# A change to a kernel

A Trainium2 kernel in raw Bass. Each change is traced through the code before it is run; then its result is given, and at the end why.

## The inputs

The reference program's inputs, by name, type and shape:

~~~text
L0_attn_x: float32 [8, 1024, 256]
L0_attn_Wq: float32 [256, 256]
L0_attn_bq: float32 [256]
L0_attn_Wk: float32 [256, 256]
L0_attn_bk: float32 [256]
L0_attn_Wv: float32 [256, 256]
L0_attn_bv: float32 [256]
L0_attn_Wo: float32 [256, 256]
L0_attn_bo: float32 [256]
L0_ffn_wqkv: float32 [2, 256, 1536]
L0_ffn_q_scale: float32 [2, 64]
L0_ffn_k_scale: float32 [2, 64]
L0_ffn_wo: float32 [2, 512, 256]
L0_ffn_ln_g: float32 [2, 256]
L0_ffn_ln_b: float32 [2, 256]
L0_ffn_w1: float32 [2, 256, 1364]
L0_ffn_b1: float32 [2, 1364]
L0_ffn_w2: float32 [2, 682, 256]
L0_ffn_b2: float32 [2, 256]
L0_c: float32 [8, 256]
L0_wmod: float32 [256, 1536]
~~~

## The kernel

This version passes the check below. Parts that the changes do not touch are left out, as marked.

~~~python
from contextlib import ExitStack
from functools import partial
import numpy as np
import concourse.bass as bass
from concourse import mybir
F32 = mybir.dt.float32
BF16 = mybir.dt.bfloat16
I32 = mybir.dt.int32
ALU = mybir.AluOpType
ACT = mybir.ActivationFunctionType
AX = mybir.AxisListType
P = 128
D = 256
KC = D // P
# ... lines 15 to 22 stand in the diff
LV = LD + 1
HID = 682
HC = -(-HID // P)
LAST = HID - (HC - 1) * P
WINDOW = 128
# ... lines 28 to 36 stand in the diff
def bank_turns():
    turn, count = {}, [0] * 4
    for key, bank in [(("A", k), b) for k, b in FILLS_A] + [((l, k), b) for l in range(DEPTH) for k, b in FILLS_L]:
        turn[key] = (bank, count[bank])
# ... lines 41 to 47 stand in the diff
    (0, "sim3"), (0, "exp3"), (0, "turn_p2"), (0, "weigh1"), (1, "gelu0"), (1, "widen2"), (1, "gelu1"), (1, "gelu2"),
    (0, "turn_p3"), (0, "weigh2"), (1, "narrow"), (0, "weigh3"), (1, "turn_x"), (1, "project_k"), (0, "turn_o"),
    (1, "project_q"), (0, "project_o"), (1, "rotate_q"), (1, "project_v")]
TO_ATTENTION = ("turn_x", "project_k", "project_q", "project_v")
# ... lines 52 to 65 stand in the diff
    for l in range(DEPTH):
        for a in range(STREAMS):
            if (a, l) == (0, 0):
                continue
            other, lo = 1 - a, l if a == 1 else l - 1
            for who, step in ATTEND_BESIDE_FFN:
# ... lines 72 to 75 left out
                elif lo + 1 < DEPTH:
                    order.append((other, step, lo + 1))
                if who == 1 and (other, lo) == (0, DEPTH - 1) and step in TO_LINEAR:
                    order.append((0, TO_LINEAR[step], 0))
# ... lines 80 to 86 stand in the diff
    STREAM_TILES = out.shape[1]
    ROUNDS = B // STREAMS
    TILES = STREAM_TILES // ROUNDS
    mod_dram = nc.dram_tensor("mod_rows", (B + STREAMS, 6 * D), F32, kind="Internal").ap()
    with ExitStack() as ctx:
        def sb(name, shape, dt=F32):
            return ctx.enter_context(nc.sbuf_tensor(name, shape, dt))
        def sem(name):
            return ctx.enter_context(nc.semaphore(name))
        def each(make, name, *a):
            return [make(f"{name}_{s}", *a) for s in range(STREAMS)]
# ... lines 98 to 103 left out
        BA = sb("BA", [P, 3 * D])
        BO = sb("BO", [P, D])
        B2 = sb("B2", [P, DEPTH * D])
        B1 = sb("B1", [P, DEPTH * 2 * HC])
        LN = sb("LN", [P, 2 * DEPTH * KC])
        ROT = sb("ROT", [P, DEPTH, TILES, 2, 2, LD])
        IDENT = sb("IDENT", [P, P])
# ... lines 111 to 124 stand in the diff
        kprev = each(sb, "kprev", [P, DEPTH, PAIRS, P])
        vprev = each(sb, "vprev", [P, DEPTH, LH, LV])
        st = each(sb, "st", [P, 2, 6])
        mv = each(sb, "mv", [P, 2])
        RS = sb("RS", [P, 4, 4 * LH + 2])
# ... lines 130 to 143 stand in the diff
            assert at + n <= SCRATCH
            names = " ".join("abcd"[:len(shape)])
            sizes = dict(zip("bcd", shape[1:]))
            return [t[:, at:at + n].rearrange(f"p ({names}) -> p {names}", **sizes) for t in scratch]
# ... lines 148 to 161 stand in the diff
        qk = carve(3072, 2, PAIRS, P)
        kT = carve(4608, PAIRS, P)
        pr = carve(0, 2, 4, WINDOW)
        pT = carve(1024, 2, 4, P)
# ... lines 166 to 170 left out
        bank = [[ctx.enter_context(nc.psum_tensor(f"bank_{s}_{b}", [P, 512], F32)) for b in range(4)]
                for s in range(STREAMS)]
        filled = [[sem(f"filled_{s}_{b}") for b in range(4)] for s in range(STREAMS)]
        drained = [[sem(f"drained_{s}_{b}") for b in range(4)] for s in range(STREAMS)]
        modulation_loaded, weights_loaded, rotary_loaded = sem("modulation_loaded"), sem("weights_loaded"), sem("rotary_loaded")
        silu_ready, gate_step, modrow_full, modrow_ready, mod_stored = (
            sem("silu_ready"), sem("gate_step"), sem("modrow_full"), sem("modrow_ready"), sem("mod_stored"))
# ... lines 178 to 186 stand in the diff
        squares_ready = each(sem, "squares_ready")
        q_ready, ksum_ready, knorm_ready, k_ready = (
            each(sem, "q_ready"), each(sem, "ksum_ready"), each(sem, "knorm_ready"), each(sem, "k_ready"))
        negmax_ready = each(sem, "negmax_ready")
        kv_moved = each(sem, "kv_moved")
        tail_read, tail_saved, shifted = each(sem, "tail_read"), each(sem, "tail_saved"), each(sem, "shifted")
# ... lines 193 to 198 stand in the diff
            b, turn = TURN[key]
            eng.wait_ge(drained[s][b], n[s] * FILLS[b] + (turn + AHEAD))
        def wait_filled(eng, s, n, key):
            b, turn = TURN[key]
            eng.wait_ge(filled[s][b], n[s] * FILLS[b] + (turn + 1))
        def wait_drained(eng, s, n, key):
            b, turn = TURN[key]
            eng.wait_ge(drained[s][b], n[s] * FILLS[b] + (turn + 1 + AHEAD))
        def fill(s, key):
            return filled[s][TURN[key][0]]
        def drain(s, key):
            return drained[s][TURN[key][0]]
# ... lines 211 to 217 stand in the diff
        modrow = scratch[0][0:B, 0:6 * D]
# ... lines 219 to 224 stand in the diff
            return eng.snap(reg, min_val=0, max_val=most)
        def run_passes(eng, one_pass, begin_batch=None):
            def place(j, i, last):
                n = j * TILES + i
# ... lines 229 to 238 left out
        def issue(order, steps):
            for s, step, l in order:
                if step in steps:
                    steps[step](s, l)
        block = ctx.enter_context(nc.Block())
        @block.sync
        def _(sp):
            count = [0]
            def load(dst, src):
                sp.dma_start(dst, src).then_inc(weights_loaded, 16)
                count[0] += 1
            sp.dma_start(crow.rearrange("p (c b) -> p c b", c=KC), cT.rearrange("(c p) b -> p c b", p=P)).then_inc(modulation_loaded, 16)
            for c in range(KC):
                sp.dma_start(WM[c], wmod[c * P:(c + 1) * P]).then_inc(modulation_loaded, 16)
            for s in range(STREAMS):
                sp.dma_start(xin[s][:], x[s, 0]).then_inc(xin_loaded[s], 16)
            load(IDENT[:], ident)
# ... lines 256 to 262 stand in the diff
            for l in range(DEPTH):
                load(WQKV[:, l], wqkv[l].rearrange("(c p) n -> p c n", p=P))
                load(WO[:, l], wo[l].rearrange("(c p) n -> p c n", p=P))
                load(W1[:, l], w1[l].rearrange("(c p) n -> p c n", p=P))
# ... lines 267 to 280 left out
            def one_pass(order, n, i, na, ja, next_batch):
# ... lines 282 to 284 left out
                def last_token(s, l):
                    if l == 0:
                        sp.wait_ge(tails_zeroed[s], ja[1] + 1)
# ... lines 288 to 308 left out
        def _(pe):
            def project(s, n, key, lhsT, rhs, cols, rows=P):
                wait_free(pe, s, n, key)
                for c in range(len(lhsT)):
                    mm = nc.tensor.matmul(held(s, key)[0:rows, 0:cols], lhsT[c], rhs[c],
                                          start=(c == 0), stop=(c == len(lhsT) - 1))
                mm.then_inc(fill(s, key), 1)
            def turn(s, n, key, blocks):
                wait_free(pe, s, n, key)
                for k, b in enumerate(blocks):
                    mm = nc.tensor.transpose(held(s, key)[:, k * P:(k + 1) * P], b, IDENT[:])
                mm.then_inc(fill(s, key), 1)
            def halves(t):
                return [t[:, c * P:(c + 1) * P] for c in range(KC)]
            pe.wait_ge(modulation_loaded, 48)
            pe.wait_ge(silu_ready, 1)
            for k in range(3):
                for c in range(KC):
                    mm = nc.tensor.matmul(bank[0][k][0:B, :], srow[:, c * B:(c + 1) * B], WM[c][:, k * 512:(k + 1) * 512],
                                          start=(c == 0), stop=(c == KC - 1))
                mm.then_inc(modrow_full, 1)
            pe.wait_ge(weights_loaded, 16 * WEIGHT_LOADS)
            pe.wait_ge(consts_ready, NCONST)
            pe.wait_ge(modrow_ready, 6)
            def one_pass(order, n, i, na, ja, next_batch):
                def a_turn_z(s, l):
                    pe.wait_ge(z_ready[s], na[s] * 3 + 1)
                    turn(s, na, ("A", "z"), halves(z[s]))
                def a_project(s, l):
                    wait_drained(pe, s, na, ("A", "z"))
# ... lines 339 to 387 stand in the diff
                        pe.wait_ge(xl_ready[s], n[s] + 1)
                    else:
                        wait_drained(pe, s, n, (l - 1, "w2"))
                    turn(s, n, (l, "x"), halves(xl[s]))
# ... lines 392 to 396 left out
                def turn_q(s, l):
                    pe.wait_ge(q_ready[s], n[s] * DEPTH + (l + 1))
                    turn(s, n, (l, "qT"), [qk[s][:, 0, p] for p in range(PAIRS)])
                def turn_k(s, l):
                    pe.wait_ge(k_ready[s], n[s] * DEPTH + (l + 1))
                    turn(s, n, (l, "kT"), [qk[s][:, 1, p] for p in range(PAIRS)])
                def sim(p, s, l):
                    if p == 0:
                        pe.wait_ge(kv_moved[s], n[s] * (2 * DEPTH) + (2 * l + AHEAD))
# ... lines 406 to 410 left out
                    for e in range(2):
                        for kb, keys in enumerate((kprev[s][:, l, p], kT[s][:, p])):
                            col = (2 * e + kb) * WINDOW
                            mm = nc.tensor.matmul(held(s, key)[:, col:col + WINDOW], qT[s][:, e, p], keys,
# ... lines 415 to 419 left out
                def weigh_v(p, s, l):
# ... lines 421 to 424 left out
                    for e in range(2):
                        h = 2 * p + e
                        col = (h % 4) * LV
                        for kb, values in enumerate((vprev[s][:, l, h], vw[s][:, h])):
                            mm = nc.tensor.matmul(held(s, key)[:, col:col + LV], pT[s][:, p % 2, 2 * e + kb], values,
# ... lines 430 to 436 left out
                def project_o(s, l):
                    wait_drained(pe, s, n, (l, "o"))
                    project(s, n, (l, "wo"), [oT[s][:, c] for c in range(INNER // P)], [WO[:, l, c] for c in range(INNER // P)], D)
                def turn_z(s, l):
                    pe.wait_ge(z_ready[s], n[s] * 3 + (2 + l))
                    turn(s, n, (l, "z"), halves(z[s]))
                def widen(m, s, l):
# ... lines 444 to 446 left out
                    for k in range(2):
                        rows = LAST if 2 * m + k == HC - 1 else P
                        for g in range(2):
                            at = g * HID + (2 * m + k) * P
                            for c in range(KC):
                                mm = nc.tensor.matmul(held(s, key)[0:rows, (2 * k + g) * P:(2 * k + g + 1) * P],
                                                      W1[:, l, c, at:at + rows], zT[s][:, c, 0:P],
                                                      start=(c == 0), stop=(c == KC - 1))
                    mm.then_inc(fill(s, key), 1)
                def narrow(s, l):
                    key = (l, "w2")
                    wait_free(pe, s, n, key)
                    for m in range(HC):
                        if m % 2 == 0:
                            wait_drained(pe, s, n, (l, f"ag{m // 2}"))
                        rows = LAST if m == HC - 1 else P
# ... lines 463 to 470 stand in the diff
                for p in range(PAIRS):
                    steps.update({f"sim{p}": partial(sim, p), f"turn_p{p}": partial(turn_p, p), f"weigh{p}": partial(weigh_v, p)})
                steps.update({f"widen{m}": partial(widen, m) for m in range(HC // 2)})
                issue(order, steps)
            run_passes(pe, one_pass)
        @block.scalar
        def _(act):
# ... lines 478 to 480 left out
            act.wait_ge(consts_ready, NCONST)
            act.wait_ge(mod_stored, 32)
            def copy(dst, src):
                return nc.scalar.activation(dst, src, ACT.Copy)
            def load_modulation(s, j):
                act.wait_ge(y_ready[s], j * TILES + AHEAD)
# ... lines 487 to 494 left out
            def one_pass(order, n, i, na, ja, next_batch):
                def affine_z(s, n, key, scale, bias):
                    wait_filled(act, s, n, key)
                    for c in range(KC):
                        ins = nc.scalar.activation(zT[s][:, c, 0:P], held(s, key)[:, c * P:(c + 1) * P], ACT.Identity,
                                                   scale=scale[c], bias=bias[c])
                    ins.then_inc(drain(s, key), 1)
                def a_h(s, l):
                    if s == 0 and next_batch:
                        load_modulation(s, ja[s])
                    act.wait_ge(mod_loaded[s], ja[s] * 32 + 32)
                    affine_z(s, na, ("A", "z"), [modT[s][:, KC + c:KC + c + 1] for c in range(KC)],
                             [modT[s][:, c:c + 1] for c in range(KC)])
# ... lines 508 to 525 stand in the diff
                    copy(zT[s][:, 1, 0:1], tailcol[s][:, l:l + 1]).then_inc(tail_used[s], 1)
                    copy(zT[s][:, 0, 0:P], held(s, key)[:, 0:P])
                    copy(zT[s][:, 1, 1:P + 1], held(s, key)[:, P:2 * P])
                    act.wait_ge(tail_used[s], n[s] * DEPTH + (l + 1))
                    copy(tailcol[s][:, l:l + 1], held(s, key)[:, 2 * P - 1:2 * P]).then_inc(drain(s, key), 1)
# ... lines 531 to 535 left out
                def keep_v(s, l):
                    wait_filled(act, s, n, (l, "v"))
                    act.wait_ge(kv_moved[s], n[s] * (2 * DEPTH) + (2 * l + AHEAD))
                    copy(vw[s][:, :, 0:LD], held(s, (l, "v"))[:].rearrange("p (h d) -> p h d", h=LH)).then_inc(drain(s, (l, "v")), 1)
                def turned(name, s, l):
                    dst = {"kT": kT, "o": oT}[name]
                    wait_filled(act, s, n, (l, name))
                    copy(dst[s].rearrange("p a t -> p (a t)"), held(s, (l, name))[:]).then_inc(drain(s, (l, name)), 1)
                def turned_q(s, l):
                    wait_filled(act, s, n, (l, "qT"))
                    for e in range(2):
                        rows = slice(e * LD, (e + 1) * LD)
                        ins = copy(qT[s][rows, e].rearrange("p a t -> p (a t)"), held(s, (l, "qT"))[rows])
                    ins.then_inc(drain(s, (l, "qT")), 1)
                def probs(p, s, l):
                    key = (l, f"sim{p}")
                    act.wait_ge(negmax_ready[s], n[s] * (PAIRS * DEPTH) + (PAIRS * l + p + 1))
                    for e in range(2):
                        h = 2 * p + e
                        ins = nc.scalar.activation(pr[s][:, p % 2, 2 * e:2 * e + 2].rearrange("p a t -> p (a t)"),
                                                   held(s, key)[:, e * 2 * WINDOW:(e + 1) * 2 * WINDOW], ACT.Exp,
                                                   scale=RS[:, 3, QCOL[s] + h:QCOL[s] + h + 1], bias=mx[s][:, 1, h:h + 1])
                    ins.then_inc(drain(s, key), 1)
                def turned_p(p, s, l):
                    key = (l, f"p{p}")
                    wait_filled(act, s, n, key)
                    copy(pT[s][:, p % 2].rearrange("p a t -> p (a t)"), held(s, key)[:]).then_inc(drain(s, key), 1)
# ... lines 563 to 566 left out
                def gelus(pair, s, l):
                    for m in (2 * pair, 2 * pair + 1):
                        key = (l, f"ag{m // 2}")
                        if m % 2 == 0:
                            wait_filled(act, s, n, key)
                        rows = LAST if m == HC - 1 else P
                        b = (l * 2 + 1) * HC + m
# ... lines 574 to 580 stand in the diff
                steps.update({f"exp{p}": partial(probs, p) for p in range(PAIRS)})
                steps.update({f"turn_p{p}": partial(turned_p, p) for p in range(PAIRS // 2)})
                steps.update({f"gelu{m}": partial(gelus, m) for m in range(HC // 2)})
                issue(order, steps)
            run_passes(act, one_pass, begin_batch)
        @block.vector
        def _(dve):
            V = nc.vector
            V.memset(ZERO[:], 0.0).then_inc(consts_ready, 1)
            for k, ahead in enumerate(given_ahead):
                V.memset(RS[:, 0, k:k + 1], 0.0).then_inc(ahead, AHEAD)
# ... lines 592 to 598 stand in the diff
                src = bank[0][k // 2][0:B, (k % 2) * D:(k % 2 + 1) * D]
                dst = modrow[:, k * D:(k + 1) * D]
                if k in (0, 3):
                    V.tensor_copy(dst, src).then_inc(modrow_ready, 1)
                elif k in (1, 4):
                    V.tensor_scalar(dst, src, 1.0, None, ALU.add).then_inc(modrow_ready, 1)
                else:
# ... lines 606 to 608 left out
                    V.tensor_scalar(modtmp[:, 0:D], src, 0.0, 2.0, ALU.is_ge, ALU.mult).then_inc(gate_step, 1)
                    V.tensor_scalar(modtmp[:, D:2 * D], src, -1.0, 0.25, ALU.mult, ALU.max).then_inc(gate_step, 1)
                    dve.wait_ge(gate_step, before + 2)
                    V.tensor_tensor(modtmp[:, D:2 * D], src, modtmp[:, D:2 * D], ALU.max).then_inc(gate_step, 1)
                    dve.wait_ge(gate_step, before + 3)
                    V.scalar_tensor_tensor(out=dst, in0=modtmp[:, 0:D], scalar=-1.0, in1=modtmp[:, D:2 * D],
                                           op0=ALU.add, op1=ALU.mult).then_inc(modrow_ready, 1)
# ... lines 616 to 622 stand in the diff
            ins.then_inc(consts_ready, 1)
# ... lines 624 to 630 stand in the diff
                    V.memset(tailrow[s][:], 0.0).then_inc(tails_zeroed[s], 1)
            def one_pass(order, n, i, na, ja, next_batch):
                links = [0 if order is FIRST else CHAIN_FIRST]
                def link(ins):
                    links[0] += 1
                    ins.then_inc(chain, 1)
                    dve.wait_ge(chain, n[0] * CHAIN + links[0])
# ... lines 638 to 640 left out
                def rsqrt(cols, ready=None):
                    first_guess(cols)
                    v, r, t = (RS[:, a, cols] for a in range(3))
                    for k in range(3):
                        link(V.tensor_tensor(t, r, r, ALU.mult))
                        link(V.scalar_tensor_tensor(out=t, in0=t, scalar=-0.5, in1=v, op0=ALU.mult, op1=ALU.mult))
                        ins = V.scalar_tensor_tensor(out=r, in0=t, scalar=1.5, in1=r, op0=ALU.add, op1=ALU.mult)
                        if ready and k == 2:
                            ins.then_inc(ready, 1)
                        else:
                            link(ins)
                def variance(s, parts, between=None):
                    for k, part in enumerate(parts):
                        if k == 1:
                            between()
                        ins = V.bn_stats(st[s][:, k], part)
# ... lines 657 to 660 left out
                def scaled(s, parts):
                    at = 0
                    for part in parts:
                        w = part.shape[1]
                        ins = V.tensor_scalar(z[s][:, at:at + w], part, mv[s][:, 0:1], RS[:, 1, LNCOL[s]:LNCOL[s] + 1],
# ... lines 666 to 668 left out
                def normalise(s, parts, between=None):
# ... lines 670 to 673 left out
                    for _ in range(3):
                        link(V.tensor_scalar(t, r, r, minus_half_v, ALU.mult, ALU.mult))
                        link(V.tensor_scalar(r, t, 1.5, r, ALU.add, ALU.mult))
# ... lines 677 to 683 stand in the diff
                    wait_filled(dve, s, na, ("A", "qk"))
                    V.tensor_tensor(qkb[s].rearrange("p h d -> p (h d)"), held(s, ("A", "qk"))[:], BA[:, 0:2 * D],
                                    ALU.add).then_inc(drain(s, ("A", "qk")), 1)
# ... lines 687 to 724 stand in the diff
                    dve.wait_ge(mod_loaded[s], ja[s] * 32 + 32)
                    V.tensor_tensor(branch[s][:, 0:D], held(s, key)[:, 0:D], BO[:], ALU.add).then_inc(drain(s, key), 1)
                    wait_drained(dve, s, na, key)
                    link(V.tensor_tensor(branch[s][:, 0:D], branch[s][:, 0:D], mod[s][:, 0:D], ALU.mult))
                    V.tensor_tensor(x1[s][:], branch[s][:, 0:D], xin[s][:], ALU.add).then_inc(x1_ready[s], 1)
                def modulate(s, l):
# ... lines 731 to 733 left out
                    V.tensor_tensor(xl[s][:], z[s][:], mod[s][:, D:2 * D], ALU.add).then_inc(xl_ready[s], 1)
                def rotate(q, s, l):
                    key = (l, "qk"[q])
                    got = held(s, key)[:]
# ... lines 738 to 741 left out
                    V.tensor_tensor(rot2[s][:, q].rearrange("p h (b d) -> p h b d", b=2),
                                    got.rearrange("p (h b d) -> p h b d", h=LH, b=2)[:, :, ::-1],
                                    factor[1].rearrange("p o (b d) -> p o b d", b=2).to_broadcast((P, LH, 2, LD // 2)),
                                    ALU.mult).then_inc(drain(s, key), 1)
                    if q == 0:
                        wait_drained(dve, s, n, key)
                        V.tensor_tensor(qk[s][:, 0].rearrange("p a t -> p (a t)"), rot1[s][:, 0].rearrange("p h d -> p (h d)"),
                                        rot2[s][:, 0].rearrange("p h d -> p (h d)"), ALU.add).then_inc(q_ready[s], 1)
# ... lines 750 to 789 left out
                    V.tensor_tensor(xl[s][:], xl[s][:], held(s, (l, "wo"))[:, 0:D], ALU.add).then_inc(drain(s, (l, "wo")), 1)
                def norm(s, l):
# ... lines 792 to 805 left out
                def gates(m, s, l):
                    key = (l, f"ag{m}")
                    dve.wait_ge(gelu_ready[s], n[s] * (HC * DEPTH) + (l * HC + 2 * m + 2))
                    for k in (2 * m, 2 * m + 1):
                        rows = LAST if k == HC - 1 else P
                        b = (l * 2) * HC + k
                        at = 2 * (k % 2) * P
                        ins = V.scalar_tensor_tensor(out=hid[s][0:rows, k], in0=held(s, key)[0:rows, at:at + P],
                                                     scalar=B1[0:rows, b:b + 1], in1=gl[s][0:rows, k],
                                                     op0=ALU.add, op1=ALU.mult)
                    ins.then_inc(drain(s, key), 1)
                def add_ffn(s, l):
                    wait_filled(dve, s, n, (l, "w2"))
                    dve.wait_ge(xb_ready[s], n[s] * DEPTH + (l + 1))
                    dve.wait_ge(tail_saved[s], n[s] * (16 * DEPTH) + (16 * (l + 1) + AHEAD))
                    V.tensor_tensor(xl[s][:], xb[s][:], held(s, (l, "w2"))[:, 0:D], ALU.add).then_inc(drain(s, (l, "w2")), 1)
                    if l == DEPTH - 1:
                        finish(s)
                def finish(s):
                    wait_drained(dve, s, n, (DEPTH - 1, "w2"))
                    dve.wait_ge(y_stored[s], n[s] * 16 + AHEAD)
                    link(V.tensor_tensor(y[s][:], xl[s][:], mod[s][:, 3 * D:], ALU.mult))
                    V.tensor_tensor(y[s][:], y[s][:], x1[s][:], ALU.add).then_inc(y_ready[s], 1)
# ... lines 829 to 835 stand in the diff
                         "project_o": add_attention, "norm": norm, "narrow": add_ffn}
                steps.update({f"sim{p}": partial(rowmax, p) for p in range(PAIRS)})
                steps.update({f"turn_p{p}": partial(turned_p, p) for p in range(PAIRS // 2, PAIRS)})
# ... lines 839 to 843 left out
        def _(pool):
            G = nc.gpsimd
            pool.wait_ge(consts_ready, NCONST)
            pool.wait_ge(rotary_loaded, 16 * DEPTH)
            pool.wait_ge(weights_loaded, 16 * WEIGHT_LOADS)
            for l in range(DEPTH):
                for q in range(2):
                    for f in range(2):
# ... lines 852 to 855 left out
                        G.tensor_tensor(fac, fac, sc.unsqueeze(1).to_broadcast((P, TILES, 2, LD // 2)), ALU.mult).then_inc(factors_ready, 1)
            def one_pass(order, n, i, na, ja, next_batch):
                def rotate_k(s, l):
                    wait_drained(pool, s, n, (l, "k"))
                    k = qk[s][:, 1].rearrange("p a t -> p (a t)")
                    G.tensor_tensor(k, rot1[s][:, 1].rearrange("p h d -> p (h d)"), rot2[s][:, 1].rearrange("p h d -> p (h d)"),
                                    ALU.add).then_inc(ksum_ready[s], 1)
# ... lines 863 to 865 left out
                    G.tensor_tensor(k, k, RS[:, 1, KCOL[s]:KCOL[s] + LH].unsqueeze(2).to_broadcast((P, LH, LD)), ALU.mult).then_inc(k_ready[s], 1)
                def move_kv(s, l):
                    wait_filled(pool, s, n, (l, "o1"))
                    G.tensor_tensor(kprev[s][:, l], kT[s][:], ZERO[:].unsqueeze(2).to_broadcast((P, PAIRS, P)),
                                    ALU.add).then_inc(kv_moved[s], 1)
                    G.tensor_scalar(vprev[s][:, l], vw[s][:], 1.0, 0.0, ALU.mult, ALU.add).then_inc(kv_moved[s], 1)
# ... lines 872 to 878 stand in the diff
    from concourse.bass_utils import run_bass_kernel_spmd
    def of(name):
        return np.ascontiguousarray(inputs[name])
    x = of("L0_attn_x")
    B, N, _ = x.shape
    R, T = B // STREAMS, N // P
# ... lines 885 to 893 left out
    scale = base[None, :] ** power[:, None]
# ... lines 895 to 901 left out
    blockdiag = np.zeros((P, KC, AG, AV), f4)
# ... lines 903 to 905 left out
    this = np.where(r[None, :] <= r[:, None], 0.0, MASKED)
# ... lines 907 to 932 left out
    got = run_bass_kernel_spmd(nc, [arrays], core_ids=[0]).results[0]["out_x"]
    return got.reshape(STREAMS, R, T, P, D).transpose(1, 0, 2, 3, 4).reshape(B, N, D)
~~~

## The check

Each version is built for the chip and then run in the instruction-level simulator with its race detector on. The run must end, and the outputs must be finite and agree with the reference within bounds. A version can fail by a data race, a semaphore race, a deadlock, NaN or inf, wrong values, a read of memory that it has not written, or a refusal by the build. The simulator fills memory that was never written with NaN and refuses most reads of bytes that still belong to an earlier tile.

## Change 1, to the kernel above

~~~diff
--- before.py
+++ after.py
@@ -15,8 +15,9 @@
 STREAMS = 2
 AH, AD = 16, 16
 AG = P // AD
-QUARTERS = 4
 AV = AD + 1
+ROWS = 32
+GROUPS = P // ROWS
 DEPTH, LH, LD = 2, 8, 64
 INNER = LH * LD
 PAIRS = LH // 2
@@ -28,9 +29,8 @@
 MASKED = -1e30
 EPS_LN, EPS_DEN = 1e-5, 1e-6
 MAGIC = float(0x5F3759DF)
-FILLS_A = [("z", 0), ("qk", 1), ("v", 2), ("phi", 3),
-           ("score0", 1), ("score1", 0), ("score2", 3), ("score3", 1), ("num", 2), ("kv", 0),
-           ("o", 3), ("wo", 1)]
+FILLS_A = [("z", 0), ("qk", 1), ("v", 2), ("cum", 0), ("k", 1), ("q", 3),
+           ("score0", 0), ("score1", 1), ("score2", 2), ("score3", 3), ("num", 0), ("kv", 1), ("wo", 2)]
 FILLS_L = [("x", 1), ("k", 3), ("q", 2), ("v", 0), ("kT", 0), ("qT", 1),
            ("sim0", 1), ("sim1", 2), ("p0", 0), ("sim2", 1), ("p1", 0), ("sim3", 2), ("p2", 0), ("o0", 3),
            ("p3", 0), ("o1", 3), ("o", 0), ("wo", 1), ("z", 2), ("ag0", 3), ("ag1", 0), ("ag2", 1), ("w2", 2)]
@@ -41,7 +41,7 @@
         count[bank] += 1
     return turn, count
 TURN, FILLS = bank_turns()
-STEPS_A = ["norm_a", "turn_z_a", "project_a", "turn_phi", "scores", "numerators", "turn_o_a", "out_a", "modulate"]
+STEPS_A = ["norm_a", "turn_z_a", "project_a", "cumulate", "turn_phi", "scores", "numerators", "out_a", "modulate"]
 ATTEND_BESIDE_FFN = [
     (0, "turn_k"), (0, "turn_q"), (1, "norm"), (0, "sim0"), (0, "sim1"), (1, "turn_z"), (0, "exp0"), (0, "exp1"),
     (1, "widen0"), (0, "turn_p0"), (0, "sim2"), (0, "exp2"), (0, "turn_p1"), (0, "weigh0"), (1, "widen1"),
@@ -52,14 +52,14 @@
 TO_LINEAR = {"widen1": "norm_a", "turn_x": "turn_z_a", "project_k": "project_a"}
 ATTEND_BESIDE_LINEAR = [
     (0, "turn_x"), (1, "norm_a"), (0, "project_k"), (0, "project_q"), (0, "rotate_q"), (1, "turn_z_a"),
-    (0, "project_v"), (1, "project_a"), (0, "turn_k"), (0, "turn_q"), (0, "sim0"), (0, "exp0"), (1, "turn_phi"),
+    (0, "project_v"), (1, "project_a"), (0, "turn_k"), (0, "turn_q"), (1, "cumulate"), (0, "sim0"), (0, "exp0"), (1, "turn_phi"),
     (0, "sim1"), (0, "exp1"), (0, "turn_p0"), (0, "sim2"), (0, "exp2"), (1, "scores"), (0, "turn_p1"), (0, "weigh0"),
-    (0, "sim3"), (0, "exp3"), (1, "numerators"), (1, "turn_o_a"), (0, "turn_p2"), (0, "weigh1"), (1, "out_a"),
+    (0, "sim3"), (0, "exp3"), (1, "numerators"), (0, "turn_p2"), (0, "weigh1"), (1, "out_a"),
     (0, "turn_p3"), (0, "weigh2"), (0, "weigh3"), (1, "modulate"), (0, "turn_o"), (0, "project_o"), (1, "turn_x"),
     (1, "project_k"), (1, "project_q"), (1, "rotate_q"), (1, "project_v")]
 LINEAR_BESIDE_FFN = [
-    (0, "turn_phi"), (1, "norm"), (0, "scores"), (0, "numerators"), (1, "turn_z"), (0, "turn_o_a"), (1, "widen0"),
-    (0, "out_a"), (1, "widen1"), (1, "gelu0"), (0, "modulate"), (1, "widen2"), (1, "gelu1"), (1, "gelu2"),
+    (0, "cumulate"), (1, "norm"), (0, "turn_phi"), (1, "turn_z"), (0, "scores"), (1, "widen0"), (0, "numerators"),
+    (1, "widen1"), (1, "gelu0"), (0, "out_a"), (1, "widen2"), (1, "gelu1"), (0, "modulate"), (1, "gelu2"),
     (1, "narrow")]
 def issue_order():
     order = [(s, step, 0) for s, step in ATTEND_BESIDE_LINEAR]
@@ -80,7 +80,7 @@
     return order + [(s, step, DEPTH - 1) for s, step in LINEAR_BESIDE_FFN]
 ORDER = issue_order()
 FIRST = [(0, step, 0) for step in STEPS_A]
-CHAIN_FIRST, CHAIN = 25, 191
+CHAIN_FIRST, CHAIN = 27, 195
 def adaln_block(nc, x, waT, woaT, ba, bo, wqkv, qs, ks, wo, ln_g, ln_b, w1, b1, w2, b2, cT, wmod,
                 rotary, ident, causal, blockdiag, window, out):
     B = cT.shape[1]
@@ -111,14 +111,16 @@
         IDENTB = sb("IDENTB", [P, P], BF16)
         CAUSAL = sb("CAUSAL", [P, P])
         ZERO = sb("ZERO", [P, 1])
-        BLOCKDIAG = sb("BLOCKDIAG", [P, AH * AV])
+        BLOCKDIAG = sb("BLOCKDIAG", [P, P])
+        PARITY = sb("PARITY", [P, 2])
         WINDOWB = sb("WINDOWB", [P, 2, 2 * 2 * WINDOW], BF16)
         xin = each(sb, "xin", [P, D])
         x1 = each(sb, "x1", [P, D])
         xl = each(sb, "xl", [P, D])
         mod = each(sb, "mod", [P, 4 * D])
         modT = each(sb, "modT", [P, 2 * KC])
-        state = each(sb, "state", [P, AH * AV])
+        state = each(sb, "state", [P, KC, P])
+        cum = each(sb, "cum", [P, D])
         tailcol = each(sb, "tailcol", [P, DEPTH])
         tailrow = each(sb, "tailrow", [1, DEPTH, P])
         qT = each(sb, "qT", [P, 2, PAIRS, P])
@@ -130,14 +132,14 @@
         KCOL, QCOL, LNCOL = (0, 3 * LH + 2), (LH, 2 * LH + 2), (2 * LH + 1, 2 * LH)
         z = each(sb, "z", [P, D])
         zT = each(sb, "zT", [P, KC, P + 1])
-        v1 = each(sb, "v1", [P, AH, AV])
+        vpad = each(sb, "vpad", [P, AH // 2, 2, 2 * AD])
         vw = each(sb, "vw", [P, LH, LV])
         mx = each(sb, "mx", [P, 2, LH])
         rd = each(sb, "rd", [P, 2, AH])
         xs2 = each(sb, "xs2", [P, P])
         spare = each(sb, "spare", [P, 1])
         y = each(sb, "y", [P, D])
-        SCRATCH = 5632
+        SCRATCH = 5120
         scratch = each(sb, "scratch", [P, SCRATCH])
         def carve(at, *shape):
             n = int(np.prod(shape))
@@ -148,14 +150,16 @@
         qkb = carve(0, 2 * AH, AD)
         ex = carve(512, 2 * AH, AD)
         below = carve(1024, 2 * AH, AD)
-        spreadq = carve(0, KC, AG, P)
-        t0 = carve(0, AH * AV)
-        branch = carve(512, D)
         phi = carve(2048, 2, D)
-        phiT = carve(2560, 2, KC, P)
-        sm = carve(3072, AH, P)
-        oa = carve(5120, AH, AD)
-        oaT = carve(5376, KC, P)
+        prod = carve(2560, AH, AD)
+        qn = carve(2816, AH, AD)
+        kphiT = carve(0, KC, P)
+        qphiT = carve(256, KC, P)
+        spreadq = carve(512, KC, 2, P)
+        oaT = carve(1024, KC, P)
+        t0 = carve(1280, KC, P)
+        branch = carve(1536, D)
+        sm = carve(3072, GROUPS, KC, 2, P)
         sq = carve(0, 2, LH, LD)
         rot1 = carve(1024, 2, LH, LD)
         rot2 = carve(2048, 2, LH, LD)
@@ -178,9 +182,9 @@
         consts_ready, factors_ready = sem("consts_ready"), sem("factors_ready")
         xin_loaded, mod_loaded, tails_zeroed, state_zeroed = (
             each(sem, "xin_loaded"), each(sem, "mod_loaded"), each(sem, "tails_zeroed"), each(sem, "state_zeroed"))
-        spread_by_scalar, spread_by_vector = each(sem, "spread_by_scalar"), each(sem, "spread_by_vector")
         chain = sem("vector_chain")
         z_ready = each(sem, "z_ready")
+        blockdiag_kept, qn_ready = sem("blockdiag_kept"), each(sem, "qn_ready")
         exp_ready, below_ready, phi_ready, state_ready, x1_ready, xl_ready, y_ready, y_stored = (
             each(sem, "exp_ready"), each(sem, "below_ready"), each(sem, "phi_ready"), each(sem, "state_ready"),
             each(sem, "x1_ready"), each(sem, "xl_ready"), each(sem, "y_ready"), each(sem, "y_stored"))
@@ -193,6 +197,8 @@
         tail_used = each(sem, "tail_used")
         gelu_ready = each(sem, "gelu_ready")
         xb_ready = each(sem, "xb_ready")
+        def values(s):
+            return vpad[s].rearrange("p g e (f d) -> p g (e f) d", d=AD)[:, :, 0:4:3]
         def held(s, key):
             return bank[s][TURN[key][0]]
         def wait_free(eng, s, n, key):
@@ -211,7 +217,7 @@
         AHEAD = 1
         given_ahead = [*drained[0], *drained[1], *state_ready, *kv_moved, *tail_saved, *y_ready, *y_stored]
         WEIGHT_LOADS = 8 + 5 * DEPTH + 5
-        NCONST = 12
+        NCONST = 14
         WM = [ROT[:, l].rearrange("p t q f d -> p (t q f d)")[:, 0:6 * D] for l in range(DEPTH)]
         crow = z[0][:, 0:KC * B]
         srow = z[1][:, 0:KC * B]
@@ -219,6 +225,7 @@
         modtmp = scratch[0][0:B, 6 * D:8 * D]
         scales = y[0][:, 0:DEPTH * 2 * LD].rearrange("p (l q d) -> p l q d", l=DEPTH, q=2)
         windowf = scratch[1][:, 0:2 * 4 * WINDOW]
+        blockdiagf = scratch[1][:, 2 * 4 * WINDOW:2 * 4 * WINDOW + AH * AV]
         def own(eng, value, most):
             reg = eng.alloc_register(f"own_{nc.next_id()}")
             eng.reg_mov(reg, value)
@@ -256,7 +263,7 @@
             load(WA[:], waT.rearrange("(c p) n -> p c n", p=P))
             load(BA[:], ba.partition_broadcast(P).rearrange("p o n -> p (o n)"))
             load(CAUSAL[:], causal)
-            load(BLOCKDIAG[:], blockdiag)
+            load(blockdiagf, blockdiag)
             load(WOA[:], woaT.rearrange("(c p) n -> p c n", p=P))
             load(BO[:], bo.partition_broadcast(P).rearrange("p o n -> p (o n)"))
             load(windowf, window)
@@ -339,49 +346,52 @@
                     h = [zT[s][:, c, 0:P] for c in range(KC)]
                     project(s, na, ("A", "qk"), h, [WA[:, c, 0:2 * D] for c in range(KC)], 2 * D)
                     project(s, na, ("A", "v"), h, [WA[:, c, 2 * D:] for c in range(KC)], D)
+                def a_cumulate(s, l):
+                    pe.wait_ge(phi_ready[s], na[s] + 1)
+                    pe.wait_ge(state_zeroed[s], ja[s] + 1)
+                    project(s, na, ("A", "cum"), [CAUSAL[:], IDENT[:, P - 1:P].to_broadcast((P, P))], [phi[s][:, 1], cum[s][:]], D)
+                    turn(s, na, ("A", "k"), halves(phi[s][:, 1]))
                 def a_turn_phi(s, l):
-                    pe.wait_ge(phi_ready[s], na[s] + 1)
-                    turn(s, na, ("A", "phi"), [phi[s][:, q, c * P:(c + 1) * P] for q in range(2) for c in range(KC)])
+                    pe.wait_ge(qn_ready[s], na[s] + 1)
+                    turn(s, na, ("A", "q"), halves(qn[s].rearrange("p h d -> p (h d)")))
                 def a_scores(s, l):
-                    wait_drained(pe, s, na, ("A", "phi"))
-                    for m in range(QUARTERS):
-                        key = ("A", f"score{m}")
-                        wait_free(pe, s, na, key)
-                        c, g = m // 2, m % 2 * (AG // 2)
-                        if c == 0:
-                            for who in (spread_by_scalar, spread_by_vector):
-                                pe.wait_ge(who[s], na[s] * 2 + (m % 2 + 1))
-                        nc.tensor.matmul(held(s, key)[:], phiT[s][:, 1, c], spreadq[s][:, c, g:g + AG // 2].rearrange("p g t -> p (g t)"),
-                                         start=True, stop=True).then_inc(fill(s, key), 1)
+                    wait_drained(pe, s, na, ("A", "k"))
+                    wait_drained(pe, s, na, ("A", "q"))
+                    for c in range(KC):
+                        for g in range(GROUPS):
+                            key = ("A", f"score{g}")
+                            if c == 0:
+                                wait_free(pe, s, na, key)
+                            rows = slice(g * ROWS, (g + 1) * ROWS)
+                            mm = nc.tensor.matmul(held(s, key)[:, c * 2 * P:(c + 1) * 2 * P], kphiT[s][rows, c],
+                                                  spreadq[s][rows, c].rearrange("p e t -> p (e t)"), start=True, stop=True)
+                            if c == KC - 1:
+                                mm.then_inc(fill(s, key), 1)
                 def a_numerators(s, l):
                     key = ("A", "num")
                     wait_free(pe, s, na, key)
                     pe.wait_ge(state_ready[s], na[s] + AHEAD)
-                    pe.wait_ge(state_zeroed[s], ja[s] + 1)
                     acc = held(s, key)
-                    w = AG * AV
                     for c in range(KC):
-                        nc.tensor.matmul(acc[:, c * w:(c + 1) * w], phiT[s][:, 0, c], state[s][:, c * w:(c + 1) * w],
+                        nc.tensor.matmul(acc[:, c * P:(c + 1) * P], state[s][:, c], qphiT[s][:, c],
                                          start=(c == 0), stop=False, skip_group_check=True)
-                    wait_drained(pe, s, na, ("A", "v"))
-                    for h in range(AH):
-                        if h % (AH // QUARTERS) == 0:
-                            wait_drained(pe, s, na, ("A", f"score{h // (AH // QUARTERS)}"))
-                        mm = nc.tensor.matmul(acc[:, h * AV:(h + 1) * AV], sm[s][:, h], v1[s][:, h],
-                                              start=False, stop=(h == AH - 1), skip_group_check=True)
+                    for g in range(GROUPS):
+                        wait_drained(pe, s, na, ("A", f"score{g}"))
+                    for c in range(KC):
+                        for e in range(2):
+                            for g in range(GROUPS):
+                                mm = nc.tensor.matmul(acc[g * ROWS:(g + 1) * ROWS, c * P:(c + 1) * P],
+                                                      vpad[s][:, c * GROUPS + g, e], sm[s][:, g, c, e],
+                                                      start=False, stop=(c == KC - 1 and e == 1), skip_group_check=True)
                     mm.then_inc(fill(s, key), 1)
                     key = ("A", "kv")
                     wait_free(pe, s, na, key)
                     for c in range(KC):
-                        mm = nc.tensor.matmul(held(s, key)[:, c * w:(c + 1) * w], phi[s][:, 1, c * P:(c + 1) * P],
-                                              v1[s][:, c * AG:(c + 1) * AG].rearrange("p h d -> p (h d)"), start=True, stop=True)
+                        mm = nc.tensor.matmul(held(s, key)[:, c * P:(c + 1) * P], phi[s][:, 1, c * P:(c + 1) * P],
+                                              values(s)[:, c * GROUPS:(c + 1) * GROUPS], start=True, stop=True)
                     mm.then_inc(fill(s, key), 1)
-                def a_turn_o(s, l):
+                def a_out(s, l):
                     wait_drained(pe, s, na, ("A", "num"))
-                    flat = oa[s].rearrange("p h d -> p (h d)")
-                    turn(s, na, ("A", "o"), halves(flat))
-                def a_out(s, l):
-                    wait_drained(pe, s, na, ("A", "o"))
                     project(s, na, ("A", "wo"), [oaT[s][:, c] for c in range(KC)], [WOA[:, c] for c in range(KC)], D)
                 def turn_x(s, l):
                     if l == 0:
@@ -463,8 +473,8 @@
                         mm = nc.tensor.matmul(held(s, key)[:, 0:D], hid[s][0:rows, m], W2[0:rows, l, m],
                                               start=(m == 0), stop=(m == HC - 1))
                     mm.then_inc(fill(s, key), 1)
-                steps = {"turn_z_a": a_turn_z, "project_a": a_project, "turn_phi": a_turn_phi, "scores": a_scores,
-                         "numerators": a_numerators, "turn_o_a": a_turn_o, "out_a": a_out,
+                steps = {"turn_z_a": a_turn_z, "project_a": a_project, "cumulate": a_cumulate, "turn_phi": a_turn_phi, "scores": a_scores,
+                         "numerators": a_numerators, "out_a": a_out,
                          "turn_x": turn_x, "turn_q": turn_q, "turn_k": turn_k, "turn_o": turn_o,
                          "project_o": project_o, "turn_z": turn_z, "narrow": narrow}
                 steps.update({f"project_{k}": partial(project_qkv, k) for k in "qkv"})
@@ -508,18 +518,19 @@
                 def a_exp(s, l):
                     act.wait_ge(below_ready[s], na[s] + 1)
                     nc.scalar.activation(ex[s][:], below[s][:], ACT.Exp).then_inc(exp_ready[s], 1)
-                def a_phiT(s, l):
-                    key = ("A", "phi")
+                def a_kphiT(s, l):
+                    wait_filled(act, s, na, ("A", "k"))
+                    copy(kphiT[s].rearrange("p c t -> p (c t)"), held(s, ("A", "k"))[:, 0:D]).then_inc(drain(s, ("A", "k")), 1)
+                def a_qphiT(s, l):
+                    key = ("A", "q")
                     wait_filled(act, s, na, key)
-                    copy(phiT[s].rearrange("p q c t -> p (q c t)"), held(s, key)[:]).then_inc(drain(s, key), 1)
-                    wait_drained(act, s, na, key)
-                    for g in range(0, AG, 2):
-                        ins = nc.scalar.activation(spreadq[s][:, :, g], phiT[s][:, 0], ACT.Copy, scale=BLOCKDIAG[:, g * AV:g * AV + 1])
-                        if g % (AG // 2) == AG // 2 - 2:
-                            ins.then_inc(spread_by_scalar[s], 1)
+                    got = held(s, key)[:, 0:D].rearrange("p (c t) -> p c t", c=KC)
+                    copy(qphiT[s][:], got)
+                    nc.scalar.activation(spreadq[s][:, :, 0], got, ACT.Copy, scale=PARITY[:, 0:1])
+                    nc.scalar.activation(spreadq[s][:, :, 1], got, ACT.Copy, scale=PARITY[:, 1:2]).then_inc(drain(s, key), 1)
                 def a_oT(s, l):
-                    wait_filled(act, s, na, ("A", "o"))
-                    copy(oaT[s].rearrange("p c t -> p (c t)"), held(s, ("A", "o"))[:, 0:D]).then_inc(drain(s, ("A", "o")), 1)
+                    wait_filled(act, s, na, ("A", "num"))
+                    copy(oaT[s].rearrange("p c t -> p (c t)"), held(s, ("A", "num"))[:, 0:D]).then_inc(drain(s, ("A", "num")), 1)
                 def shift_x(s, l):
                     key = (l, "x")
                     wait_filled(act, s, n, key)
@@ -574,7 +585,7 @@
                         at = (2 * (m % 2) + 1) * P
                         nc.scalar.activation(gl[s][0:rows, m], held(s, key)[0:rows, at:at + P], ACT.Gelu,
                                              bias=B1[0:rows, b:b + 1]).then_inc(gelu_ready[s], 1)
-                steps = {"turn_z_a": a_h, "project_a": a_exp, "turn_phi": a_phiT, "turn_o_a": a_oT,
+                steps = {"turn_z_a": a_h, "project_a": a_exp, "cumulate": a_kphiT, "turn_phi": a_qphiT, "numerators": a_oT,
                          "turn_x": shift_x, "project_q": partial(squares, 0), "project_k": partial(squares, 1),
                          "project_v": keep_v, "turn_q": turned_q, "turn_k": partial(turned, "kT"),
                          "turn_o": partial(turned, "o"), "turn_z": affine}
@@ -592,7 +603,7 @@
             for s in range(STREAMS):
                 V.memset(kprev[s][:], 0.0).then_inc(consts_ready, 1)
                 V.memset(vprev[s][:], 0.0).then_inc(consts_ready, 1)
-                V.memset(v1[s][:], 1.0).then_inc(consts_ready, 1)
+                V.memset(vpad[s][:], 0.0).then_inc(consts_ready, 1)
                 V.memset(vw[s][:], 1.0).then_inc(consts_ready, 1)
             dve.wait_ge(modrow_full, 3)
             for k in range(6):
@@ -616,7 +627,13 @@
             dve.wait_ge(weights_loaded, 16 * WEIGHT_LOADS)
             V.tensor_copy(IDENTB[:], IDENT[:]).then_inc(consts_ready, 1)
             V.tensor_copy(WINDOWB[:].rearrange("p f n -> p (f n)"), windowf).then_inc(consts_ready, 1)
-            dve.wait_ge(consts_ready, 11)
+            groups = blockdiagf[:, 0:AG * AV].rearrange("p (g v) -> p g v", g=AG)
+            V.tensor_copy(BLOCKDIAG[:].rearrange("p (g d) -> p g d", g=AG), groups[:, :, 0:AD]).then_inc(blockdiag_kept, 1)
+            dve.wait_ge(blockdiag_kept, 1)
+            for e in range(2):
+                V.tensor_reduce(PARITY[:, e:e + 1], BLOCKDIAG[:].rearrange("p (g e d) -> p e g d", e=2, d=AD)[:, e, :, 0],
+                                AX.X, ALU.add).then_inc(consts_ready, 1)
+            dve.wait_ge(consts_ready, 13)
             dve.wait_ge(mod_stored, 32)
             for s in range(STREAMS):
                 ins = V.memset(qT[s][:], 0.0)
@@ -624,7 +641,9 @@
             dve.wait_ge(factors_ready, 4 * DEPTH)
             dve.wait_ge(consts_ready, NCONST)
             def begin_batch(j):
-                V.memset(state[1][:], 0.0).then_inc(state_zeroed[1], 1)
+                dve.wait_ge(state_ready[1], j * TILES + AHEAD)
+                V.memset(state[1][:], 0.0)
+                V.memset(cum[1][:], 0.0).then_inc(state_zeroed[1], 1)
                 for s in range(STREAMS):
                     dve.wait_ge(tail_saved[s], j * (16 * DEPTH * TILES) + AHEAD)
                     V.memset(tailcol[s][:], 0.0)
@@ -677,7 +696,9 @@
                     return scaled(s, parts)
                 def a_norm(s, l):
                     if s == 0 and next_batch:
-                        V.memset(state[s][:], 0.0).then_inc(state_zeroed[s], 1)
+                        dve.wait_ge(state_ready[s], na[s] + AHEAD)
+                        V.memset(state[s][:], 0.0)
+                        V.memset(cum[s][:], 0.0).then_inc(state_zeroed[s], 1)
                     dve.wait_ge(xin_loaded[s], na[s] * 16 + 16)
                     normalise(s, [xin[s][:]]).then_inc(z_ready[s], 1)
                 def a_bias(s, l):
@@ -687,38 +708,34 @@
                     wait_drained(dve, s, na, ("A", "qk"))
                     V.tensor_scalar(below[s][:], qkb[s][:], 0.0, None, ALU.min).then_inc(below_ready[s], 1)
                     wait_filled(dve, s, na, ("A", "v"))
-                    V.tensor_tensor(v1[s][:, :, 0:AD], held(s, ("A", "v"))[:, 0:D].rearrange("p (h d) -> p h d", h=AH),
-                                    BA[:, 2 * D:].rearrange("p (h d) -> p h d", h=AH), ALU.add).then_inc(drain(s, ("A", "v")), 1)
+                    V.tensor_tensor(values(s), held(s, ("A", "v"))[:, 0:D].rearrange("p (g e d) -> p g e d", e=2, d=AD),
+                                    BA[:, 2 * D:].rearrange("p (g e d) -> p g e d", e=2, d=AD), ALU.add).then_inc(drain(s, ("A", "v")), 1)
                 def a_phi(s, l):
                     dve.wait_ge(exp_ready[s], na[s] + 1)
                     V.scalar_tensor_tensor(out=phi[s].rearrange("p q (h d) -> p (q h) d", d=AD), in0=qkb[s][:], scalar=0.0,
                                            in1=ex[s][:], op0=ALU.max, op1=ALU.add).then_inc(phi_ready[s], 1)
-                def a_spread(s, l):
-                    wait_drained(dve, s, na, ("A", "phi"))
-                    for g in range(1, AG, 2):
-                        ins = V.tensor_scalar(spreadq[s][:, :, g], phiT[s][:, 0], BLOCKDIAG[:, g * AV:g * AV + 1], None, ALU.mult)
-                        if g % (AG // 2) == AG // 2 - 1:
-                            ins.then_inc(spread_by_vector[s], 1)
+                def a_denominators(s, l):
+                    key = ("A", "cum")
+                    wait_filled(dve, s, na, key)
+                    queries = phi[s][:, 0].rearrange("p (h d) -> p h d", h=AH)
+                    link(V.tensor_tensor(prod[s][:], held(s, key)[:, 0:D].rearrange("p (h d) -> p h d", h=AH), queries, ALU.mult))
+                    V.tensor_copy(cum[s][:], held(s, key)[:, 0:D]).then_inc(drain(s, key), 1)
+                    link(V.tensor_reduce(rd[s][:, 0], prod[s][:], AX.X, ALU.add))
+                    link(V.tensor_scalar(rd[s][:, 0], rd[s][:, 0], EPS_DEN, None, ALU.add))
+                    link(V.reciprocal(rd[s][:, 1], rd[s][:, 0]))
+                    V.tensor_tensor(qn[s][:], queries, rd[s][:, 1].unsqueeze(2).to_broadcast((P, AH, AD)),
+                                    ALU.mult).then_inc(qn_ready[s], 1)
                 def a_mask(s, l):
-                    for m in range(QUARTERS):
-                        key = ("A", f"score{m}")
+                    for g in range(GROUPS):
+                        key = ("A", f"score{g}")
                         wait_filled(dve, s, na, key)
-                        per = AH // QUARTERS
-                        V.tensor_tensor(sm[s][:, m * per:(m + 1) * per], held(s, key)[:].rearrange("p (h t) -> p h t", h=per),
-                                        CAUSAL[:].unsqueeze(1).to_broadcast((P, per, P)), ALU.mult).then_inc(drain(s, key), 1)
-                def a_divide(s, l):
-                    key = ("A", "num")
-                    wait_filled(dve, s, na, key)
-                    num = held(s, key)[:, 0:AH * AV].rearrange("p (h d) -> p h d", h=AH)
-                    link(V.tensor_scalar(rd[s][:, 0].unsqueeze(2), num[:, :, AD:AV], EPS_DEN, None, ALU.add))
-                    link(V.reciprocal(rd[s][:, 1], rd[s][:, 0]))
-                    V.tensor_tensor(oa[s][:], num[:, :, 0:AD], rd[s][:, 1].unsqueeze(2).to_broadcast((P, AH, AD)),
-                                    ALU.mult).then_inc(drain(s, key), 1)
+                        V.tensor_tensor(sm[s][:, g].rearrange("p c e t -> p (c e) t"), held(s, key)[:].rearrange("p (h t) -> p h t", h=2 * KC),
+                                        CAUSAL[:].unsqueeze(1).to_broadcast((P, 2 * KC, P)), ALU.mult).then_inc(drain(s, key), 1)
+                def a_state(s, l):
                     key = ("A", "kv")
                     wait_filled(dve, s, na, key)
-                    V.tensor_tensor(t0[s][:], held(s, key)[:, 0:AH * AV], BLOCKDIAG[:], ALU.mult).then_inc(drain(s, key), 1)
-                    wait_drained(dve, s, na, key)
-                    V.tensor_tensor(state[s][:], state[s][:], t0[s][:], ALU.add).then_inc(state_ready[s], 1)
+                    V.tensor_tensor(t0[s][:], held(s, key)[:, 0:D].rearrange("p (c t) -> p c t", c=KC),
+                                    BLOCKDIAG[:].unsqueeze(1).to_broadcast((P, KC, P)), ALU.mult).then_inc(drain(s, key), 1)
                 def a_add(s, l):
                     key = ("A", "wo")
                     wait_filled(dve, s, na, key)
@@ -829,7 +846,7 @@
                 def project_a(s, l):
                     a_bias(s, l)
                     a_phi(s, l)
-                steps = {"norm_a": a_norm, "project_a": project_a, "turn_phi": a_spread, "scores": a_mask, "numerators": a_divide,
+                steps = {"norm_a": a_norm, "project_a": project_a, "cumulate": a_denominators, "scores": a_mask, "numerators": a_state,
                          "out_a": a_add, "modulate": modulate,
                          "rotate_q": partial(rotate, 0), "project_k": partial(rotate, 1),
                          "turn_q": query_norms, "weigh1": partial(divide, 0), "weigh3": partial(divide, 1),
@@ -872,7 +889,10 @@
                 def add_b2(s, l):
                     wait_drained(pool, s, n, (l, "wo"))
                     G.tensor_tensor(xb[s][:], xl[s][:], B2[:, l * D:(l + 1) * D], ALU.add).then_inc(xb_ready[s], 1)
-                issue(order, {"project_k": rotate_k, "weigh3": move_kv, "project_o": add_b2})
+                def add_state(s, l):
+                    wait_drained(pool, s, na, ("A", "kv"))
+                    G.tensor_tensor(state[s][:], state[s][:], t0[s][:], ALU.add).then_inc(state_ready[s], 1)
+                issue(order, {"numerators": add_state, "project_k": rotate_k, "weigh3": move_kv, "project_o": add_b2})
             run_passes(pool, one_pass)
 def kernel(**inputs):
     import concourse.bacc as bacc
~~~

### Trace

1. The hunks in order.
 - Constants: `ROWS=32`, `GROUPS=4`. FILLS_A is rewritten with 13 fills over four banks. The step orders gain `cumulate` and lose `turn_o_a`. CHAIN_FIRST goes 25 to 27, CHAIN 191 to 195.
 - Tiles: BLOCKDIAG [P,P], PARITY, state [P,2,128], cum, vpad. SCRATCH is 5120, with new carves including `t0` at 1280.
 - Semaphores: the spread ones go; blockdiag_kept and qn_ready come. NCONST is 14. blockdiag loads through scratch[1].
 - PE: cumulate, 32-row scores, transposed numerators, kv, out.
 - ACT: kphiT, qphiT and spreadq, oaT from num.
 - DVE: constants, waited zeroings, denominators, mask, `a_state` writing only t0.
 - Pool: `add_state` reads t0 and updates state.

2. Do the fill counts agree? Bank 0 has z, cum, score0, num; bank 1 has qk, k, score1, kv; bank 2 has v, score2, wo; bank 3 has q, score3. PE issues them in that order on each bank. Each fill has one drain: cum by the DVE copy, k and q by ACT, scores by DVE, num by ACT, kv and wo by DVE. The cum drain sits on the copy, which follows the linked product, so both PSUM reads are covered. The counts hold.

3. Does the chain count agree? `a_denominators` links four times (product, reduce, add, reciprocal). The removed divide linked twice. FIRST gains 2, giving 27. A full pass handles both streams and gains 4, giving 195.

4. Constants. ZERO gives 1, the eight memsets make 9, the two copies 11, the two PARITY reductions 13, the qT memset 14. DVE waits for 13 before the qT memset and for 14 after it; PE, ACT and Pool wait for 14. `blockdiagf` covers 1024 to 1296 of scratch[1], beside windowf at 0 to 1024. BLOCKDIAG is waited for through blockdiag_kept before PARITY reads it. PARITY column e sums the blocks of parity e, so each partition gets 0 or 1.

5. Is the arithmetic right? CAUSAL is 1 where key <= query, so as lhsT it gives a prefix sum over tokens. The broadcast IDENT column 127 adds cum's row 127, which is the carried total. q is divided by the denominator before it is transposed, and both the state term and the score term are linear in q. `values` picks (e f) indices 0 and 3 of 0..3, the diagonal halves of vpad. The other halves stay at the memset 0. For g=0, c=0, e=0 the output rows 0 to 31 receive head 0 in rows 0 to 15 and zeros below; e=1 fills head 1. The last trip, g=3, c=1, e=1, writes rows 96 to 127 with pair 7. num is already [feature, token], so oaT needs no transpose.

6. Could PE tiles collide or lose bits? Scores for g=0..3 use row tiles starting at 0, 32, 64, 96 and write four separate banks; c=1 returns each row tile to its own bank. The Trainium skill warns about different row tiles in one bank, which does not occur here. In num, c=0 has start=True over all 128 partitions and clears the bank's bits. c=1 overwrites clear columns, and the 32-row column tiles then add onto set bits. This group closes.

7. Are cum and state zeroed safely? For stream 0, DVE waits `state_ready[s] >= na + 1`, which means all na earlier Pool additions have finished. Each addition follows the kv drain, hence PE's earlier state reads. The two memsets are on one in-order DVE queue, and the increment is on the second. PE waits for state_zeroed in cumulate, ahead of both reads. The next read of state waits state_ready.

8. Scratch lifetimes for ordinary producers. kphiT 0–256 overwrites qkb, but ACT waits for the k fill, which followed phi_ready. spreadq 512–1024 overwrites ex after the q fill, behind DVE's phi. oaT 1024–1280 overwrites below after the exp. sm is 3072–5120, exactly 2048 floats. PE's oaT read ends before the wo fill, which DVE waits for. These close.

9. What of t0, whose reader has moved to another engine? t0 is `carve(1280, KC, P)`, floats 1280–1535. DVE writes it and increments the kv drain. Pool does `wait_drained(pool, s, na, ("A", "kv"))`, reads t0, and increments `state_ready[s]`. The write-to-read direction is ordered. The next writers of the bytes are the question. `rot1 = carve(1024, 2, LH, LD)` covers 1024–2047, and rot1[:, 0] is 1024–1535. So `rotate(0)` at layer 0 overwrites all 256 floats of t0, on DVE.

10. Does anything order that DVE write behind Pool's read? After a_state, DVE runs a_add (waits the wo fill, mod_loaded, the wo drain) and modulate. PE then turns x, ACT shifts, PE projects k and q, and DVE rotates 1, then 0. PE's wo fill depends on num, drained by ACT, and on bank 2. PE's q fill is on bank 2 behind wo's drain. None of these waits for Pool. state_ready is waited for only at the following tile's numerators and at zeroing, both after rotate(0).

11. Could a later Pool increment carry the order? In stream 0's first tile the Pool queue is add_state(0), rotate_k(0, 0). The latter raises ksum_ready and k_ready. k_ready is awaited by PE's turn_k, which comes after `(0, "rotate_q")`. For stream 1, Pool follows add_state(1) with move_kv(0) and add_b2(0). kv_moved[0] is awaited by layer 1's keep_v and sim, and xb_ready[0] by add_ffn, all after `(1, "rotate_q")`. Lines 731 to 733 and 738 to 741 are left out; the printed lines show no Pool dependency there. Before the change t0 was read by DVE itself, so DVE's queue gave the order that is now gone.

12. How would it appear? Real time may leave Pool far ahead, since projections separate the accesses, but that is timing and not a semaphore. Pool and DVE run independently, and a delayed Pool read would add rotated queries into state. The unordered pair already exists in the first tile of stream 0 and recurs every tile in both streams.

13. Weighing: counts, banks, shapes and values close. The one fault found is the unprotected read of t0 by Pool against DVE's rot1[:, 0] write, present on every schedule as an unordered pair. The forecast is a data race report; the doubt lies in the omitted lines of modulate and rotate.

Verdict before the run: it fails with a data race (chance of passing: 25 in 100).

### Result

The version failed with a data race.

~~~text
RaceCondition: Single-core race (core 0)
WRITE(scratch_0) without proper synchronization with prior op READ(scratch_0) which is Pool instruction #14, but this WRITE is only synchronized with Pool instructions through #13.
Prior Instruction I-6616 :  PL TensorTensor wait:S[drained_0_1]>=5 out=[dt.float32@state_0_set:[[256, 128], [1, 256]]] in=[dt.float32@state_0_set:[[256, 128], [1, 256]], dt.float32@scratch_0_set+1280:[[5120, 128], [1, 256]]] op=AluOpType.add  update:S[state_ready_0]++1
Current Instruction I-4002 : DVE TensorTensor out=[dt.float32@scratch_0_set+1024:[[5120, 128], [1, 512]]] in=[dt.float32@bank_0_2_set:[[512, 128], [1, 512]], dt.float32@ROT_set:R[DVE_tmp_4005][[4096, 128], [0, 8], [1, 64]]] op=AluOpType.mult 
~~~

## Trying a fix

Steps 9 to 11 found it: I-6616 is `add_state` reading `t0` at scratch_0+1280, and I-4002 is `rotate(0)` writing `rot1[:, 0]` from 1024. DVE knows Pool only through #13, not #14, so `a_add` must await that addition's `state_ready`.

~~~diff
--- before.py
+++ after.py
@@ -738,4 +738,5 @@
                                     BLOCKDIAG[:].unsqueeze(1).to_broadcast((P, KC, P)), ALU.mult).then_inc(drain(s, key), 1)
                 def a_add(s, l):
+                    dve.wait_ge(state_ready[s], na[s] + (1 + AHEAD))
                     key = ("A", "wo")
                     wait_filled(dve, s, na, key)
~~~

The count before tile na's addition is na + AHEAD, so na + 1 + AHEAD can only be met by that addition, and every later DVE write to `t0`'s bytes follows it. `numerators` precedes `out_a` in every order and Pool needs only the already issued `kv` drain, so no deadlock is expected. No increment or chain link is added. The remaining risk is a second race in the new scratch layout that this report hid. Chance of passing: 82 in 100.

The patched version passed the check.

The run confirms the cure; the patched version was not run on a chip. The forecast's "Pool needs only the already issued `kv` drain" is false: for stream 1's first tile, `rotate_k` of stream 0 stands ahead in Pool's queue with its own waits. The wait in `a_add` also gives up overlap of Pool's addition with `a_add` and `modulate`; by the printed lines, `rotate(0)` at layer 0 is a later place that would do; that placement was not run.

## Why change 1 failed

A write must be ordered after another engine's last read of the same bytes; the rule comes from the message and the code. In the starting kernel `t0` was `carve(0, AH * AV)`, floats 0 to 271, apart from `rot1`, and DVE itself added it into `state`. The Trainium skill's architecture overview calls unsynced concurrent access a real hazard. Actual corruption depends on timing and was not run.

The trace in hindsight. Steps 9 to 11 decided it. One sentence of step 11 is false: before the change DVE's queue gave no order that this pair needed, because `t0` then lay at floats 0 to 271, apart from `rot1`; the overlap came with the new address. Step 10 rested partly on left-out lines, 731 to 733 and 738 to 741; the message settles that doubt for stream 0's first tile. Step 5's statement of what `CAUSAL` holds also rests on left-out lines. Step 12's reading that timing might hide the overlap was not run. Its "rotated queries" is inexact: the write in the message stores `rot1[:, 0]`, a product of the queries and one factor, to which `rot2` is added only later. Step 11's extension to stream 1 was not shown by a failing run either; the patched version adds its wait in both streams.

To carry over. When a scratch tile moves to other bytes or its last reader moves to another engine, list the next writers of those bytes under every overlapping carve, and find, for each writer, on the reader's engine or another, a wait or an explicit drain that covers the reader's completion.
